# A change to a kernel

A Trainium2 kernel in raw Bass. Each change is traced through the code before it is run; then its result is given, and at the end why.

## The inputs

From the reference program:

~~~python
kernel_name = 'mk_adj_preln_d2_adj_r2_984c3d'
~~~

The reference program's inputs, by name, type and shape:

~~~text
x: float32 [32, 256, 128]
adj: float32 [256, 256]
L0_gnn_W1: float32 [256, 128]
L0_gnn_b1: float32 [256]
L0_gnn_g1: float32 [256]
L0_gnn_be1: float32 [256]
L0_gnn_W2: float32 [128, 256]
L0_gnn_b2: float32 [128]
L0_gnn_g2: float32 [128]
L0_gnn_be2: float32 [128]
L1_gnn_Wg0: float32 [128, 128]
L1_gnn_bg0: float32 [128]
L1_gnn_Wg1: float32 [128, 128]
L1_gnn_bg1: float32 [128]
L1_gnn_Wih: float32 [4, 512, 128]
L1_gnn_Whh: float32 [4, 512, 128]
L1_gnn_bih: float32 [4, 512]
L1_gnn_bhh: float32 [4, 512]
~~~

## The kernel

This version passes the check below. Parts that the changes do not touch are left out, as marked.

~~~python
import concourse.bass as bass
from concourse import mybir
from contextlib import ExitStack
F32 = mybir.dt.float32
F32R = mybir.dt.float32r
ALU = mybir.AluOpType
ACT = mybir.ActivationFunctionType
AX = mybir.AxisListType
P = 128
KIB = 1024
def gnn_lstm_kernel(nc, x, adj, W1, b1, g1, be1, W2, b2, g2, be2,
                    Wg0, bg0, Wg1, bg1, Wih, Whh, bih, bhh, out):
    B, N, D = x.shape
    TT = N // P
    HH = W1.shape[0] // P
    GB = 4
    NG = B // GB
    GC = GB * N
    BANK = 512
    CHUNKS = NG // 2
    CB = 2 * GB
    SKIP = Wih.shape[0]
    GATES = Wih.shape[1] // P
    RG = TT * GB
    EPS = 1e-5
    R_B1, R_G1, R_BE1 = 0, HH, 2 * HH
    R_B2, R_G2, R_BE2 = 3 * HH, 3 * HH + 1, 3 * HH + 2
    R_BIH = 3 * HH + 3
    R_BHH = R_BIH + SKIP * GATES
    R_BG = R_BHH + SKIP * GATES
    ROWS = R_BG + 2
    ctx = ExitStack()
    with ctx:
# ... lines 34 to 41 left out
        NMAT = 2 * SKIP - 1
# ... lines 43 to 46 left out
        z1 = at("z1", [P, HH, NG, GC], F32, AT_Z)
        h_hi = at("h_hi", [P, CHUNKS, CB * N], F32R, AT_Z)
        h_lo = at("h_lo", [P, CHUNKS, CB * N], F32R, AT_Z + 32 * KIB)
        z2 = at("z2", [P, NG, GC], F32, AT_Z2)
        agg_hi = at("agg_hi", [P, 2, GC], F32R, AT_Z2)
        agg_lo = at("agg_lo", [P, 2, GC], F32R, AT_Z2 + 8 * KIB)
        ones = at("ones", [P, P], F32, AT_Z2 + 16 * KIB)
# ... lines 54 to 59 left out
        w1_hi = at("w1_hi", [P, HH, P], F32R, AT_Z2 + 22 * KIB)
        w1_lo = at("w1_lo", [P, HH, P], F32R, AT_Z2 + 23 * KIB)
        adj_t = at("adj_t", [P, TT, N], F32, AT_Z2 + 24 * KIB)
# ... lines 63 to 75 left out
        g_hi = at("g_hi", [P, 2, GC], F32R, AT_Z2 + 8 * KIB)
        g_lo = at("g_lo", [P, 2, GC], F32R, AT_R + 8 * KIB)
        gate = at("gate", [P, SLOTS, GATES, BANK], F32, AT_Y)
        st1 = at("st1", [P, HH, 2 * NG, 6], F32, AT_R + 15 * KIB)
        st2 = at("st2", [P, 2 * NG, 6], F32, AT_Y)
        st_f = at("st_f", [P, HH, 5, 6], F32, AT_R + 15 * KIB + 768)
        HALF_COUNT = (NG - 2) * GC / 2
        w2_t = at("w2_t", [P, HH, P], F32, AT_R + 14 * KIB)
        raw_a = at("raw_a", [P, TT, N], F32, AT_Z + 48 * KIB)
        a_norm = at("a_norm", [P, TT, N], F32, AT_Z + 50 * KIB)
        raw_1 = at("raw_1", [P, HH, D], F32, AT_Z + 52 * KIB)
        ahat_t = at("ahat_t", [P, TT, N], F32, AT_Z + 54 * KIB)
        lnst1 = at("lnst1", [P, CHUNKS, 2 * RG, 6], F32, AT_Z + 60 * KIB)
        lnt1 = at("lnt1", [P, CHUNKS, 6, 2 * RG], F32, AT_Z + 62 * KIB)
        w1_t = at("w1_t", [P, HH, P], F32, AT_Z + 56 * KIB)
        s_t = at("s_t", [P, 2, GC], F32, AT_S)
        adj_f = at("adj_f", [P, TT, N], F32, AT_S + 12 * KIB)
        agg_t = at("agg_t", [P, 2, GC], F32, AT_Z2)
        raw_l = at("raw_l", [P, NMAT, GATES, D], F32, AT_R)
# ... lines 95 to 101 left out
        adj_hi = sb("adj_hi", [P, TT, N], F32R)
        adj_lo = sb("adj_lo", [P, TT, N], F32R)
# ... lines 104 to 106 left out
        bias_rows = sb("bias_rows", [P, 2, N])
        vec = sb("vec", [P, ROWS])
# ... lines 109 to 113 left out
        bnt = sb("bnt", [P, 4, HH])
# ... lines 115 to 118 left out
        rstd1 = sb("rstd1", [P, CHUNKS, 2 * RG])
        shift1 = sb("shift1", [P, CHUNKS, 2 * RG])
        rstd = sb("rstd", [P, 2, RG])
        shift = sb("shift", [P, 2, RG])
        ps = ctx.enter_context(nc.psum_tensor("ps", [P, 8, BANK], F32))
        def both(first):
            return ps[:, first:first + 2, :].rearrange("p a c -> p (a c)")
        def sem(name):
            return ctx.enter_context(nc.semaphore(name))
        ld_adj, ld_w1, ld_w, ld_vec, ld_lstm = (sem(n) for n in ("ld_adj", "ld_w1", "ld_w", "ld_vec", "ld_lstm"))
        EARLY = 3
        LOADS = [(0, GB // 2), (GB // 2, GB // 2), (GB, GB)] + [(c * CB, CB) for c in range(1, CHUNKS)]
        ld_x = [sem(f"ld_x{n}") for n in range(len(LOADS))]
        BATCHES = [(g * GB, GB) for g in range(EARLY, 4)] + [(c * CB, CB) for c in range(2, CHUNKS)]
        FIRST_STATS = 2 * EARLY + len(BATCHES)
        FIRST_TILES = NG + EARLY
        FIRST_TAILS = NG - EARLY
# ... lines 136 to 141 left out
        vec_ps, w2_ps, w2_sb = sem("vec_ps"), sem("w2_ps"), sem("w2_sb")
        early_ps, early_sb = sem("early_ps"), sem("early_sb")
        w1_whole, ahat_whole = sem("w1_whole"), sem("ahat_whole")
        rs_ps = sem("rs_ps")
        rs_read = sem("rs_read")
# ... lines 147 to 149 left out
        wl_ps, wl_head, wl_done = sem("wl_ps"), sem("wl_head"), sem("wl_done")
        step = sem("step")
# ... lines 152 to 156 left out
        z1_ps, z1_sb = sem("z1_ps"), sem("z1_sb")
        last_ps, last_read, vec_read = sem("last_ps"), sem("last_read"), sem("vec_read")
        bn1_ready, bn2_ready = sem("bn1_ready"), sem("bn2_ready")
        hid_ready, z2_ps, z2_sb = sem("hid_ready"), sem("z2_ps"), sem("z2_sb")
# ... lines 161 to 165 left out
        u_ps, u_head, u_tail = sem("u_ps"), sem("u_head"), sem("u_tail")
        h_ps, h_head, h_tail = sem("h_ps"), sem("h_head"), sem("h_tail")
        gates_ps = sem("gates_ps")
        gates_sb = sem("gates_sb")
        c_ready, tc_ready, h_done = sem("c_ready"), sem("tc_ready"), sem("h_done")
        even_ready, odd_ready = sem("even_ready"), sem("odd_ready")
        out_ps, row_ready, whole_rows = sem("out_ps"), sem("row_ready"), sem("whole_rows")
        out_done = sem("out_done")
        ACT_TILES = RG // 4
# ... lines 175 to 180 stand in the diff
        def half_tiles(v, h):
            return v[:, :, h * HB:(h + 1) * HB, :]
        def batch_rows(first, graphs):
            return slice(first % CB // GB * RG, (first % CB + graphs) // GB * RG)
        def half_of_group(v, h):
            return half_tiles(v.rearrange("p (t b d) -> p t b d", t=TT, b=GB), h)
        STEPS = []
        for w in range(1, SKIP + 1):
            windows = N // w
            parts = -(-windows * CB // BANK)
            for part in range(parts):
                first, end = (-(-windows * k // parts) for k in (part, part + 1))
                for s in range(w):
                    STEPS.append((w, s, part if w == 3 else first, end - first))
# ... lines 195 to 218 left out
        final_unit = (CHUNKS - 1, LAST)
        UNIT, PIECE, ROW_BANK = {}, {}, {}
# ... lines 221 to 247 left out
        def columns(half):
            return slice(half * (BANK // 2), (half + 1) * (BANK // 2))
# ... lines 250 to 253 left out
        def cell_of(c, n):
            w, s, first, count = STEPS[n]
# ... lines 256 to 260 left out
        def by_node(bank):
            return both(bank).rearrange("p (b t) -> p t b", b=GB)
        def seq(t, c, w, s, first, count):
            if w == 1:
                return t[:, c, first * CB:(first + count) * CB].rearrange("p (t b) -> p t b", b=CB)
            node, every = first * w + s, w if w % 2 else w // 2
# ... lines 267 to 272 left out
        def _(sp):
            def load_x(n):
                first, graphs = LOADS[n]
                sp.dma_start(x_row[:, first:first + graphs, :, :],
                             x[first:first + graphs, :, :].rearrange("b (p t) d -> p b t d", t=TT)).then_inc(ld_x[n], 16)
# ... lines 278 to 286 left out
            for w in range(SKIP):
                sp.dma_start(raw_l[:, w, :, :], Wih[w].rearrange("(q p) d -> p q d", p=P)).then_inc(ld_lstm, 16)
            for w in range(1, SKIP):
                sp.dma_start(raw_l[:, SKIP + w - 1, :, :], Whh[w].rearrange("(q p) d -> p q d", p=P)).then_inc(ld_lstm, 16)
            for row, v in ((R_B1, b1), (R_G1, g1), (R_BE1, be1)):
                sp.dma_start(raw_v[row:row + HH, :], v.rearrange("(k p) -> k p", p=P)).then_inc(ld_vec, 16)
            for row, v in ((R_B2, b2), (R_G2, g2), (R_BE2, be2)):
                sp.dma_start(raw_v[row:row + 1, :], v.rearrange("(k p) -> k p", p=P)).then_inc(ld_vec, 16)
            for row, v in ((R_BG, bg0), (R_BG + 1, bg1)):
# ... lines 296 to 298 left out
            for c, t, half in PIECE:
                rows = slice(c * CB + half * GB, c * CB + (half + 1) * GB)
# ... lines 301 to 305 left out
        def _(pool):
# ... lines 307 to 310 left out
            pool.memset(ones[:, :], 1.0).then_inc(const_ready, 1)
            pool.memset(powers[:, :], -0.5).then_inc(const_ready, 1)
            pool.memset(st_f[:, :, 0, 0:4:3], HALF_COUNT).then_inc(const_ready, 1)
            pool.wait_ge(const_ready, 4)
            links = {"value": 0}
            def link(instruction):
                links["value"] = links["value"] + 1
                instruction.then_inc(pstep, 1)
                pool.wait_ge(pstep, links["value"])
            def root(n, dst, v):
                pool.wait_ge(var_ready, n + 1)
                pool.tensor_tensor(dst, v, powers[:, 0:v.shape[-1]], ALU.pow).then_inc(root_ready, 1)
            def layernorm_stats(n, stats, temps, rstd_, shift_, tiles):
# ... lines 324 to 330 left out
                pool.tensor_tensor(sq, diff, diff, ALU.mult)
                pool.tensor_scalar(less_mean2, mean2, -1.0, None, ALU.mult)
                link(pool.tensor_scalar(v4, both_, 4.0 / D, 4.0 * EPS, ALU.mult, ALU.add))
# ... lines 334 to 337 left out
                pool.tensor_tensor(shift_, less_mean2, half_r, ALU.mult)
                pool.tensor_scalar(rstd_, half_r, 2.0, None, ALU.mult).then_inc(stat_ready, 1)
                pool.wait_ge(stat_ready, n + 1)
            def normalise(dst, n, g, rstd_, shift_, tails):
# ... lines 342 to 345 left out
                for m in range(RG - ACT_TILES):
                    t, b = divmod(m, GB)
                    last = pool.tensor_scalar(dst[:, k, t, b, :], x_row[:, g * GB + b, t, :],
                                              rstd_[:, m:m + 1], shift_[:, m:m + 1], ALU.mult, ALU.add)
                last.then_inc(n_ready, 1)
            root(0, deg[:, 4, :], deg[:, 3, :])
            minus_half = powers[:, 0:TT * HB].rearrange("p (t b) -> p t b", b=HB)
            for g in range(EARLY):
                c, k = divmod(g, 2)
                rows = slice(k * RG, (k + 1) * RG)
                for h in range(2):
# ... lines 357 to 361 left out
                    pool.tensor_tensor(shift_, less_mean, root_, ALU.mult).then_inc(stat_ready, 1)
# ... lines 363 to 365 left out
                    for b in range(h * HB, (h + 1) * HB):
                        m = k * RG + b
                        last = pool.tensor_scalar(normed[:, k, 0, b, :], x_row[:, g * GB + b, 0, :],
                                                  rstd1[:, c, m:m + 1], shift1[:, c, m:m + 1], ALU.mult, ALU.add)
                    last.then_inc(n_ready, 1)
            for n, (first, graphs) in enumerate(BATCHES):
                c, rows = first // CB, batch_rows(first, graphs)
                half_r, v4, less_mean2 = (lnt1[:, c, t, rows] for t in (2, 4, 5))
                pool.wait_ge(st_ready, 2 * EARLY + n + 1)
                link(pool.tensor_tensor(half_r, v4, powers[:, 0:v4.shape[-1]], ALU.pow))
                pool.tensor_tensor(shift1[:, c, rows], less_mean2, half_r, ALU.mult)
                pool.tensor_scalar(rstd1[:, c, rows], half_r, 2.0, None, ALU.mult).then_inc(stat_ready, 1)
                pool.wait_ge(stat_ready, 2 * EARLY + n + 1)
# ... lines 379 to 386 stand in the diff
                pool.wait_ge(st_ready, FIRST_STATS + 2 * g + h + 1)
                link(pool.tensor_tensor(root_, v, minus_half, ALU.pow))
                pool.tensor_tensor(shift_, less_mean, root_, ALU.mult).then_inc(stat_ready, 1)
                pool.wait_ge(stat_ready, FIRST_STATS + 2 * g + h + 1)
                pool.wait_ge(y_ready, whole(g))
                for b in range(h * HB, (h + 1) * HB):
                    last = pool.tensor_scalar(normed2[:, g, 0, b, :], x_row[:, g * GB + b, 0, :],
                                              rstd[:, g, b:b + 1], shift[:, g, b:b + 1], ALU.mult, ALU.add)
                last.then_inc(n_ready, 1)
            for g in range(2, NG):
# ... lines 397 to 402 left out
        def _(pe):
            def three(dst, w_hi, w_lo, m_hi, m_lo, start, stop):
                pe.matmul(dst, w_hi, m_hi, start=start, stop=False, skip_group_check=True)
                pe.matmul(dst, w_hi, m_lo, start=False, stop=False, skip_group_check=True)
                return pe.matmul(dst, w_lo, m_hi, start=False, stop=stop, skip_group_check=True)
            def aggregate(k, a_hi, a_lo, done, graphs=range(GB)):
                for b in graphs:
                    for m in range(TT):
                        rows = slice((m * GB + b) * D, (m * GB + b + 1) * D)
                        last = three(ps[:, 2 * k + b // 2, (b % 2) * N:(b % 2 + 1) * N], s_hi[:, k, rows], s_lo[:, k, rows],
                                     a_hi[:, m, :], a_lo[:, m, :], m == 0 and b % 2 == 0, m == TT - 1)
                last.then_inc(done, 1)
            def early_aggregate(g):
                k = g % 2
                for h in range(2):
# ... lines 418 to 420 left out
                    for b in range(h * HB, (h + 1) * HB):
                        for m in range(TT):
                            rows = slice((m * GB + b) * D, (m * GB + b + 1) * D)
                            last = pe.matmul(ps[:, 2 * k + h, (b % 2) * N:(b % 2 + 1) * N], s_t[:, k, rows], ahat_t[:, m, :],
                                             start=m == 0 and b % 2 == 0, stop=m == TT - 1, skip_group_check=True)
                    last.then_inc(early_ps, 1)
            def early_product(g):
                for c in range(2):
                    cols = slice(c * BANK, (c + 1) * BANK)
                    pe.wait_ge(early_sb, 2 * g + c + 1)
                    for hh in range(HH):
                        if g:
                            pe.wait_ge(z1_sb, 2 * (g - 1) + hh + 1)
                        last = pe.matmul(ps[:, 4 + 2 * hh + c, :], w1_t[:, hh, :], agg_t[:, g % 2, cols],
# ... lines 435 to 437 left out
            def weights_1(g, hh, c):
                cols = slice(c * BANK, (c + 1) * BANK)
                return three(ps[:, 4 + 2 * hh + c, :], w1_hi[:, hh, :], w1_lo[:, hh, :],
                             agg_hi[:, g % 2, cols], agg_lo[:, g % 2, cols], True, True)
# ... lines 442 to 448 left out
            def first_product(g):
                pe.wait_ge(agg_tail, g - EARLY + 1)
                for hh in range(HH):
                    pe.wait_ge(z1_sb, 2 * (g - 1) + hh + 1)
                    for c in range(2):
                        last = weights_1(g, hh, c)
                    last.then_inc(z1_ps, 1)
            pe.wait_ge(const_ready, 3)
            pe.wait_ge(ld_adj, 16)
            for t in range(TT):
                for n in range(TT):
                    last = pe.matmul(ps[:, 7, t:t + 1], raw_a[:, n, t:N:TT], ones[:, 0:1], start=n == 0, stop=n == TT - 1)
            last.then_inc(sums_ps, 1)
            for m in range(TT):
                for n in range(TT):
                    last = pe.transpose(ps[:, 0, m * N + n * P:m * N + (n + 1) * P],
                                        raw_a[:, n, m:N:TT], ident[:, :])
            last.then_inc(adj_ps, 1)
            pe.wait_ge(scaled, 1)
            for m in range(TT):
                for n in range(TT):
                    last = pe.transpose(ps[:, 4 + m, n * P:(n + 1) * P],
                                        a_norm[:, n, m:N:TT], ident[:, :])
# ... lines 472 to 487 left out
            for g in range(EARLY, NG - 2):
                aggregate_1(g + 1)
                first_product(g)
            aggregate_1(NG - 1)
            pe.wait_ge(agg_tail, NG - 1 - EARLY)
            pe.wait_ge(ld_vec, 16 * 10)
            pe.transpose(ps[:, 1, 0:ROWS], raw_v[:, :], ident[0:ROWS, 0:ROWS]).then_inc(vec_ps, 1)
            pe.wait_ge(ld_w, 48)
# ... lines 496 to 522 stand in the diff
                    pe.wait_ge(hid_ready, HH * (2 * i + k) + hh + 2)
                    for c in range(2):
                        last = pe.matmul(ps[:, 4 + 2 * k + c, :], w2_t[:, hh, :],
# ... lines 526 to 541 stand in the diff
            pe.wait_ge(z2_sb, NG)
            pe.wait_ge(hid_ready, HH * NG + 1)
            for c in range(2):
                for hh in range(HH):
                    last = pe.matmul(ps[:, 6 + c, :], w2_t[:, hh, :], z1[:, hh, NG - 1, c * BANK:(c + 1) * BANK],
                                     start=hh == 0, stop=hh == HH - 1, skip_group_check=True)
                last.then_inc(z2_ps, 1)
            pe.wait_ge(wl_done, 4)
            transpose_lstm(range(4, NMAT))
            def rows_again(k, bank):
                for t in range(TT):
                    for b in range(GB):
                        last = pe.transpose(ps[:, bank + t, b * D:(b + 1) * D],
                                            y_col[:, k, b * N + t * P:b * N + (t + 1) * P], ident[:, :])
                last.then_inc(y_ps, 1)
            for k, h in ((k, h) for k in range(2) for h in range(2)):
# ... lines 558 to 560 left out
                for t in range(TT):
                    for b in range(HB):
                        first = (h * HB + b) * N + t * P
                        last = pe.transpose(ps[:, (4, 2)[k] + h, (t * HB + b) * D:(t * HB + b + 1) * D],
                                            y_col[:, k, first:first + P], ident[:, :])
                last.then_inc(y_ps, 1)
            def first_aggregate(k, h):
                pe.wait_ge(n_act, FIRST_TILES + 2 * k + h + 1)
                pe.wait_ge(n_head, FIRST_TILES + 2 * k + h + 1)
                for b in range(h * HB, (h + 1) * HB):
                    for m in range(TT):
                        rows = slice((m * GB + b) * D, (m * GB + b + 1) * D)
                        last = pe.matmul(ps[:, 2 * k + h, (b % 2) * N:(b % 2 + 1) * N], s_t[:, k, rows], adj_f[:, m, :],
                                         start=m == 0 and b % 2 == 0, stop=m == TT - 1, skip_group_check=True)
                last.then_inc(agg2_ps, 1)
            def rows_first(g, bank):
                pe.wait_ge(y_ready, whole(g))
                rows_again(g % 2, bank)
# ... lines 579 to 586 left out
            def first_weights(i, k):
                pe.wait_ge(seeded_1, 2 * i + k + 1)
                for c in range(2):
                    pe.wait_ge(agg2_tail, 2 * (2 * i + k) + c + 1)
                    dst = ps[:, 4 + 2 * k + c, :]
                    cols = slice(c * BANK, (c + 1) * BANK)
                    three(dst, wg_hi[:, :], wg_lo[:, :], g_hi[:, k, cols], g_lo[:, k, cols],
                          False, True).then_inc(r_ps, 1)
            def second_weights(i, k, rows_of):
                if rows_of:
                    pe.wait_ge(x1_ready, whole(rows_of))
                for n in range(GB * TT):
                    if n % 4 == 0:
                        pe.wait_ge(r_sb, 2 * (2 * i + k) + n // 4 + 1)
                    cols = slice(n * P, (n + 1) * P)
                    dst = ps[:, 2 * k + n // 4, (n % 4) * P:(n % 4 + 1) * P]
                    last = pe.matmul(dst, r_t[:, k, cols], wg_1[:, :], start=True, stop=True)
                    if n % 4 == 3:
                        last.then_inc(u_ps, 1)
            def second_aggregate(i, k, graphs=range(GB)):
                pe.wait_ge(seeded_2, 2 * i + k + 1)
                for b in graphs:
                    if b % 2 == 0:
                        pe.wait_ge(u_tail, 2 * (2 * i + k) + b // 2 + 1)
                    for m in range(TT):
                        cols = slice(b * N + m * P, b * N + (m + 1) * P)
                        last = three(ps[:, 4 + 2 * k + b // 2, (b % 2) * N:(b % 2 + 1) * N],
                                     g_hi[:, k, cols], g_lo[:, k, cols],
# ... lines 615 to 640 left out
            pe.wait_ge(z2_sb, 2 + NG)
# ... lines 642 to 646 left out
            pe.wait_ge(wl_done, NMAT)
# ... lines 648 to 668 left out
            def last_unit():
                c, n = final_unit
                w, s, first, count = STEPS[n]
# ... lines 672 to 686 left out
            def unit(c, n, within):
                w, s, first, count = STEPS[n]
                u = UNIT[c, n]
                cols = count * CB
                x_hi, x_lo = (seq(t, c, w, s, first, count) for t in (h_hi, h_lo))
                if w == 1:
                    pe.wait_ge(h_tail, 2 + (2 * c + 2 if u < 2 else NG))
                    if u == 1:
                        pe.wait_ge(h_tail, 2 + NG - 1)
# ... lines 696 to 711 left out
            def whole_rows_out(c, t, half):
                bank = ROW_BANK[c, t, half]
# ... lines 714 to 723 left out
            def rows_out(c, t, half):
# ... lines 725 to 729 left out
                bank = ROW_BANK[c, t, half]
# ... lines 731 to 743 left out
            def next_unit(c, n, within):
                unit(c, n, within)
                u = UNIT[c, n]
                for f in gates_of(n):
                    bank = bank_of(u, f)
# ... lines 749 to 759 left out
        def _(act):
# ... lines 761 to 794 left out
            def early_aggregate_out(g, h):
                cols = slice(h * BANK, (h + 1) * BANK)
                act.wait_ge(early_ps, 2 * g + h + 1)
                act.activation(agg_t[:, g % 2, cols], ps[:, 2 * (g % 2) + h, :], ACT.Copy).then_inc(early_sb, 1)
            def aggregate_head(g):
                act.wait_ge(agg_ps, g - EARLY + 1)
                act.activation(agg_hi[:, g % 2, :], both(2 * (g % 2)), ACT.Copy).then_inc(agg_head, 1)
            def hidden(g):
                for hh in range(HH):
                    act.wait_ge(z1_ps, 2 * g + hh + 1)
                    act.activation(z1[:, hh, g, :], both(4 + 2 * hh), ACT.Copy).then_inc(z1_sb, 1)
            def next_rows_1(g):
                c, k = divmod(g, 2)
                batch = [n for n, (first, graphs) in enumerate(BATCHES) if first <= g * GB < first + graphs][0]
# ... lines 809 to 813 left out
                rows = slice(k * RG, (k + 1) * RG)
# ... lines 815 to 821 left out
            for m in range(TT):
                last = act.activation(adj_t[:, m, :], ps[:, 0, m * N:(m + 1) * N], ACT.Copy)
# ... lines 824 to 826 left out
            act.activation(ahat_t[:, 0, :], ps[:, 4, 0:N], ACT.Identity, scale=dinv[:, 0:1]).then_inc(ahat_whole, 1)
# ... lines 828 to 831 left out
            act.activation(w1_t[:, :, :].rearrange("p k c -> p (k c)"), ps[:, 6, 0:HH * P], ACT.Copy).then_inc(w1_whole, 1)
# ... lines 833 to 839 left out
            act.activation(w1_hi[:, :, :], w1_t[:, :, :], ACT.Copy).then_inc(w1_head, 1)
            act.wait_ge(ahat_whole, TT)
            act.activation(ahat_hi[:, :, :], ahat_t[:, :, :], ACT.Copy).then_inc(ahat_head, 1)
# ... lines 843 to 848 left out
            hidden(EARLY - 2)
            next_rows_1(EARLY)
            for h in range(2):
                early_aggregate_out(EARLY - 1, h)
            next_rows_1(EARLY + 1)
            for g in range(EARLY, NG):
                aggregate_head(g)
                if g == EARLY:
# ... lines 857 to 886 stand in the diff
            def batchnormed(i, k):
                act.wait_ge(y_ps, whole(2 * i + k - 2))
                if 2 * i + k == NG - 1:
                    act.wait_ge(z2_sb, 2 + NG)
                act.activation(y_col[:, k, :], z2[:, 2 * i + k, :], ACT.Identity,
                               bias=sh_a[:, 2:3], scale=sc_a[:, 2:3]).then_inc(y_ready, 1)
            def tanh_c(c, n):
                w, s, first, count = STEPS[n]
                u, cols = UNIT[c, n], count * CB
                act.wait_ge(c_ready, u + 1)
                act.activation(gate[:, u % SLOTS, 2, 0:cols], cell_of(c, n), ACT.Tanh).then_inc(tc_ready, 1)
            def last_gates_in(before):
# ... lines 899 to 902 left out
                def taken(f, half):
                    act.wait_ge(gates_ps, gate_half_at(f, half))
                    col = (w - 1) * GATES + f
                    act.activation(g_[:, f, columns(half)], ps[:, half_bank(f, half), 0:BANK // 2],
                                   ACT.Tanh if f == 2 else ACT.Sigmoid,
                                   bias=lbias[:, col:col + 1]).then_inc(gates_sb, 1)
                def whole_rows_in(c, t, half):
                    act.wait_ge(out_ps, PIECE[c, t, half] + 1)
                    rows = x_row[:, c * CB + half * GB:c * CB + (half + 1) * GB, t, :]
                    act.activation(rows, ps[:, ROW_BANK[c, t, half], :].rearrange("p (b d) -> p b d", b=GB),
                                   ACT.Copy).then_inc(whole_rows, 1)
# ... lines 914 to 929 left out
            def gates_in(c, n, before):
                w, s, first, count = STEPS[n]
                cols, u = count * CB, UNIT[c, n]
                if u >= SLOTS:
                    act.wait_ge(h_done, u - SLOTS + 1)
                for f in gates_of(n):
                    act.wait_ge(gates_ps, GATE_AT[u, f])
                    col = (w - 1) * GATES + f
                    act.activation(gate[:, u % SLOTS, f, 0:cols], ps[:, bank_of(u, f), 0:cols],
# ... lines 939 to 942 left out
            def aggregated_head(i, k):
                act.wait_ge(agg2_ps, whole(2 * i + k))
                for c in range(2):
                    act.activation(g_hi[:, k, c * BANK:(c + 1) * BANK], ps[:, 2 * k + c, :], ACT.Copy).then_inc(agg2_head, 1)
            def first_aggregated_head(k, c):
                act.wait_ge(y_ready, whole(2 + k))
                act.wait_ge(agg2_ps, 2 * k + c + 1)
                act.activation(g_hi[:, k, c * BANK:(c + 1) * BANK], ps[:, 2 * k + c, :], ACT.Copy).then_inc(agg2_head, 1)
            def first_weights_out(i, k):
                for c in range(2):
                    act.wait_ge(r_ps, 2 * (2 * i + k) + c + 1)
                    act.activation(r_t[:, k, c * BANK:(c + 1) * BANK], ps[:, 4 + 2 * k + c, :], ACT.Relu).then_inc(r_sb, 1)
            def seed(layer, k, done):
                act.activation(both(4 + 2 * k).rearrange("p (b t) -> p b t", b=GB),
                               bias_rows[:, layer, :].unsqueeze(1).broadcast_to((P, GB, N)), ACT.Copy).then_inc(done, 1)
# ... lines 958 to 966 left out
            def second_weights_head(i, k):
                for c in range(2):
                    act.wait_ge(u_ps, 2 * (2 * i + k) + c + 1)
                    act.activation(g_hi[:, k, c * BANK:(c + 1) * BANK], ps[:, 2 * k + c, :], ACT.Copy).then_inc(u_head, 1)
# ... lines 971 to 1004 left out
            def first_batchnormed(k, h):
                cols = slice(h * BANK, (h + 1) * BANK)
                act.activation(y_col[:, k, cols], z2[:, k, cols], ACT.Identity,
# ... lines 1008 to 1024 left out
            act.activation(z2[:, NG - 1, :], both(6), ACT.Copy).then_inc(z2_sb, 1)
# ... lines 1026 to 1055 left out
            for i in range(1, CHUNKS):
                graph_layers(i, i + 1 < CHUNKS, i + 3 < CHUNKS)
# ... lines 1058 to 1068 left out
        def _(dve):
            for s in (z2_sb, h_tail):
                dve.sem_inc(s, 2)
            links = {"value": 0}
            def link(instruction):
                links["value"] = links["value"] + 1
                instruction.then_inc(step, 1)
                dve.wait_ge(step, links["value"])
# ... lines 1077 to 1082 left out
                                         scalar=0.0, in1=s_hi[:, k, :].bitcast(F32), op0=ALU.max,
                                         op1=ALU.subtract).then_inc(n_tail, 1)
            def row_stats(i, k):
                for t in range(TT):
                    for b in range(GB):
                        last = dve.bn_stats(lnst[:, k, t * GB + b, :], x_row[:, i * CB + (k * GB + b), t, :])
                last.then_inc(st_ready, 1)
            def batchnorm_affine(n, stats, first, width, rows, done):
                for k, s in enumerate(stats):
# ... lines 1092 to 1098 stand in the diff
                link(dve.tensor_tensor(mu, mean, bias, ALU.add))
                link(dve.tensor_tensor(d, bias, mu, ALU.subtract))
                if n == 1:
                    dve.tensor_copy(w2_t[:, :, :], ps[:, 1, P:P + HH * P].rearrange("p (k c) -> p k c", k=HH)).then_inc(w2_sb, 1)
                dve.wait_ge(root_ready, n + 1)
                link(dve.tensor_tensor(scale, root, gamma, ALU.mult))
                if width == 1:
                    dve.scalar_tensor_tensor(out=shift_, in0=d, scalar=scale, in1=beta, op0=ALU.mult,
                                             op1=ALU.add).then_inc(done, 1)
                else:
                    link(dve.tensor_tensor(d, d, scale, ALU.mult))
                    dve.tensor_tensor(shift_, d, beta, ALU.add).then_inc(done, 1)
            def row_tiles(g, graphs):
                ready = [n for n, (first, count) in enumerate(LOADS) if first <= g * GB + graphs[0] < first + count][0]
                dve.wait_ge(ld_x[ready], 16)
                c, k = divmod(g, 2)
                for b in graphs:
                    for t in range(TT):
                        last = dve.bn_stats(lnst1[:, c, k * RG + t * GB + b, :], x_row[:, g * GB + b, t, :])
# ... lines 1118 to 1120 left out
            def early_affine(g, h):
                c, k = divmod(g, 2)
                rows = slice(k * RG, (k + 1) * RG)
# ... lines 1124 to 1128 left out
                dve.tensor_scalar(half_rows(lnt1[:, c, 5, rows], h), mean, -1.0, None, ALU.mult)
                dve.tensor_scalar(half_rows(lnt1[:, c, 4, rows], h), var, EPS, None, ALU.add).then_inc(st_ready, 1)
            def w1_parts():
                dve.wait_ge(w1_head, 1)
                dve.tensor_tensor(w1_lo[:, :, :], w1_t[:, :, :], w1_hi[:, :, :].bitcast(F32), ALU.subtract).then_inc(w1_ready, 1)
# ... lines 1134 to 1136 left out
            def batch_stats(n):
                first, graphs = BATCHES[n]
                for g in range(first // GB, (first + graphs) // GB):
                    last = row_tiles(g, range(GB))
                link(last)
                c, rows = first // CB, batch_rows(first, graphs)
# ... lines 1143 to 1148 left out
                dve.tensor_tensor(sq, diff, diff, ALU.mult)
                dve.tensor_scalar(less_mean2, mean2, -1.0, None, ALU.mult)
                link(dve.tensor_scalar(v4, both_, 4.0 / D, 4.0 * EPS, ALU.mult, ALU.add))
                dve.tensor_tensor(v4, v4, sq, ALU.add).then_inc(st_ready, 1)
            def aggregate_tail(g):
                dve.wait_ge(agg_head, g - EARLY + 1)
                dve.tensor_tensor(agg_lo[:, g % 2, :], both(2 * (g % 2)), agg_hi[:, g % 2, :].bitcast(F32),
                                  ALU.subtract).then_inc(agg_tail, 1)
            def hidden_stats(g):
                for hh in range(HH):
                    dve.wait_ge(z1_sb, 2 * g + hh + 1)
                    for c in range(2):
                        dve.bn_stats(st1[:, hh, 2 * g + c, :],
                                     z1[:, hh, g, c * BANK:(c + 1) * BANK]).then_inc(step, 1)
                        links["value"] = links["value"] + 1
# ... lines 1164 to 1167 left out
            for t in range(TT):
                last = dve.tensor_tensor(ahat_t[:, t, 0:P], raw_a[:, t, t:N:TT], ident[:, :], ALU.mult)
# ... lines 1170 to 1177 left out
            for t in range(TT):
                block_ = raw_a[:, t, t:N:TT]
# ... lines 1180 to 1182 left out
            for t in range(TT):
                last = dve.tensor_scalar(a_norm[:, t, :], raw_a[:, t, :], dinv[:, t:t + 1], None, ALU.mult)
# ... lines 1185 to 1187 left out
            dve.tensor_scalar(ahat_t[:, 1, :], ps[:, 5, 0:N], dinv[:, 1:2], None, ALU.mult).then_inc(ahat_whole, 1)
# ... lines 1189 to 1200 left out
            for g in range(EARLY, NG - 1):
                aggregate_tail(g)
                if g + 2 < NG:
                    rows_tail(normed, EARLY + g + 2, g % 2)
                hidden_stats(g - 1)
            dve.wait_ge(step, links["value"])
            for hh in range(HH):
                last = dve.bn_aggr(mv[:, hh, :], st1[:, hh, 0:2 * (NG - 2), :])
            link(last)
            dve.wait_ge(const_ready, 5)
            dve.tensor_copy(st_f[:, :, 0, 1:5:3], mv[:, 0:HH, 0:1].broadcast_to((P, HH, 2)))
            link(dve.tensor_scalar(st_f[:, :, 0, 2:6:3], mv[:, 0:HH, 1:2].broadcast_to((P, HH, 2)), HALF_COUNT, None, ALU.mult))
            dve.wait_ge(vec_ps, 1)
            dve.wait_ge(w2_ps, 1)
            dve.tensor_copy(vec[:, :], ps[:, 1, 0:ROWS]).then_inc(vec_read, 1)
# ... lines 1216 to 1235 stand in the diff
            dve.tensor_copy(adj_f[:, :, :], adj_t[:, :, :])
            dve.wait_ge(ld_w, 48)
            split(wg_hi[:, :], wg_lo[:, :], raw_g[:, 0, :])
            dve.tensor_copy(wg_1[:, :], raw_g[:, 1, :])
            def lstm_tail(n, bank):
                dve.wait_ge(wl_head, n + 1)
# ... lines 1242 to 1267 stand in the diff
                dve.wait_ge(y_ps, whole(2 * i + k))
                g4 = x_row[:, bass.ds(i * CB + k * GB, GB), :, :].rearrange("p b t d -> p t b d")
                dve.tensor_tensor(g4, ps[:, bank:bank + 2, :].rearrange("p t (b d) -> p t b d", b=GB), g4,
                                  ALU.add).then_inc(x1_ready, 1)
            def first_half_group(k, h):
                n = 2 * k + h
                dve.wait_ge(y_ps, n + 1)
                rows = x_row[:, k * GB + h * HB:k * GB + (h + 1) * HB, :, :].rearrange("p b t d -> p t b d")
                link(dve.tensor_tensor(rows, ps[:, (4, 2)[k] + h, :].rearrange("p (t b d) -> p t b d", t=TT, b=HB), rows, ALU.add))
                tiles = [t * GB + b for t in range(TT) for b in range(h * HB, (h + 1) * HB)]
                for m in tiles:
                    last = dve.bn_stats(lnst[:, k, m, :], x_row[:, k * GB + m % GB, m // GB, :])
# ... lines 1280 to 1285 left out
                dve.tensor_scalar(half_rows(lnt[:, k, 5, :], h), mean, -1.0, None, ALU.mult)
                dve.tensor_scalar(half_rows(lnt[:, k, 4, :], h), var, EPS, None, ALU.add).then_inc(st_ready, 1)
            def first_aggregated_tail(k, c):
                cols = slice(c * BANK, (c + 1) * BANK)
                dve.wait_ge(agg2_head, 2 * k + c + 1)
                dve.tensor_tensor(g_lo[:, k, cols], ps[:, 2 * k + c, :], g_hi[:, k, cols].bitcast(F32),
                                  ALU.subtract).then_inc(agg2_tail, 1)
            def aggregated_tail(i, k):
                for c in range(2):
                    cols = slice(c * BANK, (c + 1) * BANK)
                    dve.wait_ge(agg2_head, 2 * (2 * i + k) + c + 1)
                    dve.tensor_tensor(g_lo[:, k, cols], ps[:, 2 * k + c, :], g_hi[:, k, cols].bitcast(F32),
                                      ALU.subtract).then_inc(agg2_tail, 1)
            def second_weights_tail(i, k):
                for c in range(2):
                    cols = slice(c * BANK, (c + 1) * BANK)
                    dve.wait_ge(u_head, 2 * (2 * i + k) + c + 1)
                    dve.tensor_tensor(g_lo[:, k, cols], ps[:, 2 * k + c, :], g_hi[:, k, cols].bitcast(F32),
# ... lines 1304 to 1337 left out
            lstm_tail(6, ps[:, LSTM_BANK[6], :])
# ... lines 1339 to 1359 left out
            for i in range(1, CHUNKS):
                graph_layers(i, i + 1 < CHUNKS, i < CHUNKS - 2)
            def count(instruction):
                links["value"] = links["value"] + 1
                instruction.then_inc(step, 1)
                return links["value"]
            def result(c, n):
                w, s, first, count = STEPS[n]
                return gate[:, UNIT[c, n] % SLOTS, 3, 0:count * CB]
            def h_product(c, n):
# ... lines 1370 to 1372 left out
                if n == LAST:
                    odd = sum_odd[c % 3][:, 1:P:2, :]
                    dve.tensor_tensor(odd, o_.rearrange("p (t b) -> p t b", b=CB), tc_.rearrange("p (t b) -> p t b", b=CB),
                                      ALU.mult).then_inc(h_done, 1)
                    return None
                return count(dve.tensor_tensor(o_, o_, tc_, ALU.mult))
            def h_parts(c, n):
                w, s, first, windows = STEPS[n]
# ... lines 1381 to 1384 left out
            def head_of(c, n, h_there):
                hi, lo, h_ = h_parts(c, n)
                dve.wait_ge(step, h_there)
                return count(dve.tensor_copy(hi, h_))
            def tail_of(c, n, head_there):
                hi, lo, h_ = h_parts(c, n)
                dve.wait_ge(step, head_there)
# ... lines 1392 to 1414 left out
            def last_unit(before):
# ... lines 1416 to 1420 left out
                def new_cell(half, kept):
                    dve.wait_ge(step, kept)
# ... lines 1423 to 1432 left out
                def half_product(half):
                    dve.wait_ge(tc_ready, u + 1 + half)
                    odd = sum_odd[c % 3][:, 1:P:2, half * GB:(half + 1) * GB]
                    dve.tensor_tensor(odd, of_gate(3, half), of_gate(2, half),
                                      ALU.mult).then_inc(h_done, 1)
# ... lines 1438 to 1448 left out
            for kind, *which in ORDER:
# ... lines 1450 to 1456 left out
                w, s, first, windows = STEPS[n]
                cols, u = windows * CB, UNIT[c, n]
# ... lines 1459 to 1466 left out
                if s == 0:
                    dve.tensor_tensor(c_, i_, g_, ALU.mult).then_inc(c_ready, 1)
# ... lines 1469 to 1480 left out
                if s:
                    dve.wait_ge(step, kept_there)
# ... lines 1483 to 1505 left out
~~~

## The check

Each version is built for the chip and then run in the instruction-level simulator with its race detector on. The run must end, and the outputs must be finite and agree with the reference within bounds. A version can fail by a data race, a semaphore race, a deadlock, NaN or inf, wrong values, a read of memory that it has not written, or a refusal by the build. The simulator fills memory that was never written with NaN and refuses most reads of bytes that still belong to an earlier tile. The race detector takes semaphore waits and drains, with what follows from them, as order. Queue order serves between TensorE's matmuls and transposes, except in the row-tile case below; on another engine it does not order a compute instruction's write after an earlier compute instruction's read, whatever the distance. It also counts as data races, when nothing orders them, two engines on one PSUM bank and 32-partition quadrant, reads included; two matmuls from different row tiles of one tiling mode into one bank and quadrant; and two Pool instructions in which different Q7 cores both read or both write the same 16 partitions, the cores being counted from each operand's start partition. A wait on an engine's compute instruction covers its earlier compute instructions. Most reads of SBUF or PSUM bytes last written under another tensor's name are refused, padding included.

## Change 1, to the kernel above

~~~diff
--- before.py
+++ after.py
@@ -175,6 +175,8 @@
         def whole(g):
             return 2 * g + 2 if g < 2 else g + 3
         LSTM_BANK = {4: 3, 5: 0, 6: 1}
+        LAST_BANK = {(NG - 2, 0): 4, (NG - 1, 0): 6, (NG - 2, 1): 4, (NG - 1, 1): 2}
+        EARLY_BANK = {0: 6, 1: 0}
         HB = GB // 2
         def half_rows(v, h):
             return v.rearrange("p (t b) -> p t b", b=GB)[:, :, h * HB:(h + 1) * HB]
@@ -379,8 +381,9 @@
                 for g in range(first // GB, (first + graphs) // GB):
                     rows = slice(g % 2 * RG, (g % 2 + 1) * RG)
                     normalise(normed, EARLY + g, g, rstd1[:, c, rows], shift1[:, c, rows], max(0, g - 2 - EARLY + 1))
-            root(1, bnt[:, 1, 0:HH], bnt[:, 0, 0:HH])
-            root(2, bnt[:, 1, 0:1], bnt[:, 0, 0:1])
+            for hh in range(HH):
+                root(1 + hh, bnt[:, 1, hh:hh + 1], bnt[:, 0, hh:hh + 1])
+            root(1 + HH, bnt[:, 1, 0:1], bnt[:, 0, 0:1])
             for g, h in ((g, h) for g in range(2) for h in range(2)):
                 v, less_mean = (half_rows(lnt[:, g, t, :], h) for t in (4, 5))
                 root_, shift_ = half_rows(rstd[:, g, :], h), half_rows(shift[:, g, :], h)
@@ -496,27 +499,24 @@
             for k in range(HH):
                 last = pe.transpose(ps[:, 1, P + k * P:P + (k + 1) * P], raw_2[:, k * P:(k + 1) * P], ident[:, :])
             last.then_inc(w2_ps, 1)
-            first_product(NG - 2)
+            def last_weights(g, hh):
+                for c in range(2):
+                    cols = slice(c * BANK, (c + 1) * BANK)
+                    three(ps[:, LAST_BANK[g, hh] + c, :], w1_hi[:, hh, :], w1_lo[:, hh, :],
+                          agg_hi[:, g % 2, cols], agg_lo[:, g % 2, cols], True, True).then_inc(last_ps, 1)
+            pe.wait_ge(z1_sb, 2 * (NG - 3) + 1)
+            last_weights(NG - 2, 0)
             pe.wait_ge(agg_tail, NG - EARLY)
-            for hh in range(HH):
-                pe.wait_ge(z1_sb, 2 * (NG - 2) + hh + 1)
-                for c in range(2):
-                    weights_1(NG - 1, hh, c).then_inc(last_ps, 1)
+            pe.wait_ge(z1_sb, 2 * (NG - 3) + 2)
+            last_weights(NG - 1, 0)
+            pe.wait_ge(z1_sb, 2 * (NG - 2) + 1)
+            last_weights(NG - 2, 1)
+            last_weights(NG - 1, 1)
             def transpose_lstm(matrices):
                 for n in matrices:
                     for q in range(GATES):
                         last = pe.transpose(ps[:, LSTM_BANK.get(n, n), q * P:(q + 1) * P], raw_l[:, n, q, :], ident[:, :])
                     last.then_inc(wl_ps, 1)
-            pe.wait_ge(ld_lstm, 16 * NMAT)
-            transpose_lstm((0, 2, 3))
-            pe.wait_ge(vec_read, 1)
-            pe.wait_ge(w2_sb, 1)
-            transpose_lstm((1,))
-            pe.wait_ge(z1_sb, 2 * NG)
-            pe.wait_ge(last_read, 2 * HH)
-            for m in range(TT):
-                last = pe.matmul(ps[:, 7, 0:N], ones[:, :], adj_t[:, m, :], start=m == 0, stop=m == TT - 1)
-            last.then_inc(rs_ps, 1)
             def second_product(i, k):
                 pe.wait_ge(z2_sb, 2 * i + k + 1)
                 for hh in range(HH):
@@ -526,16 +526,36 @@
                                          z1[:, hh, 2 * i + k, c * BANK:(c + 1) * BANK],
                                          start=hh == 0, stop=hh == HH - 1, skip_group_check=True)
                 last.then_inc(z2_ps, 1)
-            pe.wait_ge(z2_sb, 1)
-            for hh in range(HH):
+            def early_second(g, hh):
                 for c in range(2):
-                    pe.wait_ge(hid_ready, c + 1 if hh == 0 else HH + 1)
-                    last = pe.matmul(ps[:, 4 + c, :], w2_t[:, hh, :], z1[:, hh, 0, c * BANK:(c + 1) * BANK],
+                    if hh == 0:
+                        pe.wait_ge(hid_ready, 2 * HH - 1 if g else c + 1)
+                    else:
+                        pe.wait_ge(hid_ready, 2 * HH + 2 * g + c)
+                    last = pe.matmul(ps[:, EARLY_BANK[g] + c, :], w2_t[:, hh, :], z1[:, hh, g, c * BANK:(c + 1) * BANK],
                                      start=hh == 0, stop=hh == HH - 1, skip_group_check=True)
-            last.then_inc(z2_ps, 1)
+                if hh == HH - 1:
+                    last.then_inc(z2_ps, 1)
+            pe.wait_ge(z1_sb, 2 * NG - 2)
+            early_second(0, 0)
+            pe.wait_ge(vec_read, 1)
+            pe.wait_ge(w2_sb, 1)
+            early_second(1, 0)
+            early_second(0, 1)
+            early_second(1, 1)
+            pe.wait_ge(z1_sb, 2 * NG - 1)
+            second_product(1, 0)
+            pe.wait_ge(z1_sb, 2 * NG)
+            for m in range(TT):
+                last = pe.matmul(ps[:, 3, 0:N], ones[:, :], adj_t[:, m, :], start=m == 0, stop=m == TT - 1)
+            last.then_inc(rs_ps, 1)
+            pe.wait_ge(ld_lstm, 16 * NMAT)
+            pe.wait_ge(z2_sb, 4)
+            transpose_lstm((0, 1, 2))
+            second_product(1, 1)
             pe.wait_ge(rs_read, 1)
-            second_product(0, 1)
-            with pe.Fori(1, CHUNKS - 1) as i:
+            transpose_lstm((3,))
+            for i in range(2, CHUNKS - 1):
                 for k in range(2):
                     second_product(i, k)
             second_product(CHUNKS - 1, 0)
@@ -857,30 +877,40 @@
                     hidden(g - 1)
                 if g + 2 < NG:
                     next_rows_1(g + 2)
-                if g > EARLY:
+                if EARLY < g < NG - 1:
                     hidden(g - 1)
-            for hh in range(HH):
-                act.wait_ge(last_read, 2 * hh + 2)
-                act.activation(z1[:, hh, NG - 1, :], both(4 + 2 * hh), ACT.Copy).then_inc(z1_sb, 1)
+            def last_hidden(g, hh):
+                act.wait_ge(last_ps, 4 * hh + 2 * (g - NG + 2) + 2)
+                act.activation(z1[:, hh, g, :], both(LAST_BANK[g, hh]), ACT.Copy).then_inc(z1_sb, 1)
+            last_hidden(NG - 2, 0)
+            act.wait_ge(last_read, 2)
+            last_hidden(NG - 1, 0)
             def lstm_head(n, bank):
-                act.wait_ge(wl_ps, max(n + 1, CHUNKS))
+                act.wait_ge(wl_ps, n + 1)
                 act.activation(wl_hi[:, n, :, :].rearrange("p q c -> p (q c)"), bank, ACT.Copy).then_inc(wl_head, 1)
             def hidden_relu(g, hh, cols):
                 v = z1[:, hh, g, cols]
                 act.activation(v, v, ACT.Relu, bias=sh_a[:, hh:hh + 1], scale=sc_a[:, hh:hh + 1]).then_inc(hid_ready, 1)
             act.wait_ge(bn1_ready, 1)
+            act.wait_ge(z1_sb, 2 * NG - 2)
             for c in range(2):
                 hidden_relu(0, 0, slice(c * BANK, (c + 1) * BANK))
-            hidden_relu(0, 1, slice(0, GC))
-            for hh in range(HH):
-                hidden_relu(1, hh, slice(0, GC))
-            lstm_head(0, ps[:, 0, :])
+            hidden_relu(1, 0, slice(0, GC))
+            act.wait_ge(last_read, 4)
+            last_hidden(NG - 2, 1)
+            act.wait_ge(bn1_ready, 2)
+            for g in range(2):
+                for c in range(2):
+                    hidden_relu(g, 1, slice(c * BANK, (c + 1) * BANK))
+            act.wait_ge(last_read, 6)
+            last_hidden(NG - 1, 1)
             act.wait_ge(z1_sb, 2 * NG)
             for i in range(1, CHUNKS):
                 for k in range(2):
                     for hh in range(HH):
                         hidden_relu(2 * i + k, hh, slice(0, GC))
-                lstm_head(i, ps[:, i, :])
+                lstm_head(i - 1, ps[:, i - 1, :])
+            lstm_head(CHUNKS - 1, ps[:, CHUNKS - 1, :])
             for n in range(CHUNKS, NMAT):
                 lstm_head(n, ps[:, LSTM_BANK[n], :])
             act.wait_ge(bn2_ready, 1)
@@ -1092,7 +1122,8 @@
                     last = dve.bn_aggr(mv[:, first + k, :], s)
                 link(last)
                 mean, var = mv[:, first:first + width, 0], mv[:, first:first + width, 1]
-                v, root, mu, d = (bnt[:, t, 0:width] for t in range(4))
+                at_ = first % HH
+                v, root, mu, d = (bnt[:, t, at_:at_ + width] for t in range(4))
                 scale, shift_ = sc_a[:, first:first + width], sh_a[:, first:first + width]
                 dve.tensor_scalar(v, var, EPS, None, ALU.add).then_inc(var_ready, 1)
                 bias, gamma, beta = (vec[:, r:r + width] for r in rows)
@@ -1216,20 +1247,20 @@
             dve.wait_ge(vec_read, 1)
             aggregate_tail(NG - 1)
             for hh in range(HH):
-                dve.wait_ge(z1_sb, 2 * (NG - 2) + hh + 1)
-                for c in range(2):
-                    dve.bn_stats(st_f[:, hh, 1 + c, :], z1[:, hh, NG - 2, c * BANK:(c + 1) * BANK])
-            for hh in range(HH):
-                for c in range(2):
-                    dve.wait_ge(last_ps, 2 * hh + c + 1)
-                    dve.bn_stats(st_f[:, hh, 3 + c, :], ps[:, 4 + 2 * hh + c, :]).then_inc(last_read, 1)
-            dve.wait_ge(last_read, 2 * HH)
-            batchnorm_affine(1, [st_f[:, hh, :, :] for hh in range(HH)], 0, HH, (R_B1, R_G1, R_BE1), bn1_ready)
-            dve.wait_ge(rs_ps, 1)
-            for layer in range(2):
-                last = dve.tensor_scalar(bias_rows[:, layer, :], ps[:, 7, 0:N], vec[:, R_BG + layer:R_BG + layer + 1], None,
-                                         ALU.mult)
-            last.then_inc(rs_read, 1)
+                for g in range(NG - 2, NG):
+                    for c in range(2):
+                        tuple_ = st_f[:, hh, 2 * (g - NG + 2) + c + 1, :]
+                        if (g, hh) == (NG - 2, 0):
+                            dve.wait_ge(z1_sb, 2 * g + 1)
+                            dve.bn_stats(tuple_, z1[:, hh, g, c * BANK:(c + 1) * BANK]).then_inc(step, 1)
+                        else:
+                            dve.wait_ge(last_ps, 4 * hh + 2 * (g - NG + 2) + c + 1)
+                            dve.bn_stats(tuple_, ps[:, LAST_BANK[g, hh] + c, :]).then_inc(last_read, 1)
+                if hh == 0:
+                    links["value"] = links["value"] + 2
+                    dve.wait_ge(step, links["value"])
+                dve.wait_ge(last_read, 4 * hh + 2)
+                batchnorm_affine(1 + hh, [st_f[:, hh, :, :]], hh, 1, (R_B1 + hh, R_G1 + hh, R_BE1 + hh), bn1_ready)
             dve.tensor_tensor(lbias[:, :], vec[:, R_BIH:R_BIH + SKIP * GATES], vec[:, R_BHH:R_BHH + SKIP * GATES], ALU.add)
             dve.tensor_copy(ident_r[:, :], ident[:, :])
             split(adj_hi[:, :, :], adj_lo[:, :, :], adj_t[:, :, :])
@@ -1242,26 +1273,35 @@
                 dve.tensor_tensor(wl_lo[:, n, :, :].rearrange("p q c -> p (q c)"), bank,
                                   wl_hi[:, n, :, :].rearrange("p q c -> p (q c)").bitcast(F32),
                                   ALU.subtract).then_inc(wl_done, 1)
-            def second_out(i, k):
+            def second_out(i, k, bank):
                 dve.wait_ge(z2_ps, 2 * i + k + 1)
-                dve.tensor_copy(z2[:, 2 * i + k, :], both(4 + 2 * k)).then_inc(z2_sb, 1)
+                dve.tensor_copy(z2[:, 2 * i + k, :], both(bank)).then_inc(z2_sb, 1)
                 dve.wait_ge(z2_sb, 2 + 2 * i + k + 1)
                 for c in range(2):
                     dve.bn_stats(st2[:, 2 * (2 * i + k) + c, :],
                                  z2[:, 2 * i + k, c * BANK:(c + 1) * BANK]).then_inc(step, 1)
-            with dve.Fori(0, CHUNKS - 1) as i:
-                second_out(i, 0)
-                lstm_tail(i, ps[:, i, :])
-                second_out(i, 1)
+            for g in range(2):
+                second_out(0, g, EARLY_BANK[g])
+            for i in range(1, CHUNKS - 1):
+                second_out(i, 0, 4)
+                if i == 1:
+                    dve.wait_ge(rs_ps, 1)
+                    for layer in range(2):
+                        last = dve.tensor_scalar(bias_rows[:, layer, :], ps[:, 3, 0:N], vec[:, R_BG + layer:R_BG + layer + 1], None,
+                                                 ALU.mult)
+                    last.then_inc(rs_read, 1)
+                lstm_tail(i - 1, ps[:, i - 1, :])
+                second_out(i, 1, 6)
+            lstm_tail(CHUNKS - 2, ps[:, CHUNKS - 2, :])
             lstm_tail(CHUNKS - 1, ps[:, CHUNKS - 1, :])
-            second_out(CHUNKS - 1, 0)
+            second_out(CHUNKS - 1, 0, 4)
             for c in range(2):
                 dve.wait_ge(z2_ps, NG + c)
                 dve.bn_stats(st2[:, 2 * NG - 2 + c, :], ps[:, 6 + c, :]).then_inc(last_stats, 1)
             links["value"] = links["value"] + NG * 2 - 2
             dve.wait_ge(step, links["value"])
             dve.wait_ge(last_stats, 2)
-            batchnorm_affine(2, [st2[:, :, :]], HH, 1, (R_B2, R_G2, R_BE2), bn2_ready)
+            batchnorm_affine(1 + HH, [st2[:, :, :]], HH, 1, (R_B2, R_G2, R_BE2), bn2_ready)
             for n in range(4, 6):
                 lstm_tail(n, ps[:, LSTM_BANK[n], :])
             def add_rows(i, k, bank):
~~~

### Trace

1. The diff in order.
- Names: `LAST_BANK` and `EARLY_BANK` (PSUM banks).
- Pool: the root for BN1 is split into `root(1)` and `root(2)`, with BN2 as `root(1 + HH)`; touches `bnt`, `var_ready`, `root_ready`.
- PE: `first_product(NG - 2)` and the last product become four `last_weights` calls (`last_ps`, banks 2 to 7). The LSTM transposes and row sums move later. `early_second` handles groups 0 and 1 in banks 6/7 and 0/1. A Python loop replaces the Fori.
- ACT: the final `hidden` is dropped from the loop. `last_hidden` and a new order of `hidden_relu` follow (`z1_sb`, `hid_ready`), and `lstm_head` moves.
- DVE: `at_` column in `bnt`; BN1 runs per `hh`; `second_out` takes a bank; the row sums are read from bank 3.

2. Sizes. `LSTM_BANK` names matrices 4, 5 and 6, and `NMAT = 2 * SKIP - 1`, so SKIP is 4 and NMAT 7. The old transposes of 0 to 3 with `max(n + 1, CHUNKS)` give CHUNKS = 4 and NG = 8. HH and TT are 2, GC is 1024. `z2_sb` starts at 2 through `dve.sem_inc(s, 2)`.

3. `last_ps` and `last_read`. PE issues (6,0), (7,0), (6,1), (7,1), so `last_ps` reaches 2, 4, 6, 8. ACT waits `4 * hh + 2 * (g - NG + 2) + 2`, which gives exactly those values. DVE's per-column waits give 3,4 for (7,0), 5,6 for (6,1) and 7,8 for (7,1). `last_read` becomes 2, 4, 6, and ACT waits 2, 4, 6 before reading the same banks, so ACT and DVE do not meet on one bank. The counts agree.

4. Are the banks free before the last products? `hidden(5)` takes `z1_sb` to 11 and 12. (6,0) into 4/5 waits 11; (7,0) into 6/7 waits 12. (6,1) into 4/5 waits 13, which is `last_hidden(6,0)`; DVE reads that group from `z1` in SBUF. (7,1) goes into 2/3, where the aggregate of group 7 lay; `pe.wait_ge(agg_tail, NG - EARLY)` covers both its readers. Closed.

5. BN1 per half. DVE fills `st_f` tuples 1,2 (group 6) and 3,4 (group 7). For `hh == 0` two instructions increment `step`, and `links["value"] + 2` is awaited. The `last_read` wait is 2, then 6. `var_ready` goes 2, 3, 4, matched by roots 1, 2, 3 with `n + 1`. Columns `first % HH` are 0, 1, 0, the same ones Pool uses. Does BN2's reuse of column 0 overwrite `d` while BN1's `scalar_tensor_tensor` reads it? Links waited on within `batchnorm_affine(2, ...)` come later on DVE, and a wait covers the engine's earlier instructions. Closed.

6. `w2_t` before `early_second(0, 0)`. PE waits `w2_sb` only after that call. The call first waits `hid_ready >= 1`, which ACT reaches after `bn1_ready >= 1`, and DVE copies `w2_t` at `n == 1` ahead of the link on `scale` that precedes that increment. The order carries through. Bank 1 is overwritten by `early_second(1, 0)` only after `vec_read` and `w2_sb`. Closed.

7. `hid_ready` for groups 0 and 1. ACT's new order: group 0, `hh` 0, two columns (1, 2); group 1, `hh` 0, whole (3); then `hh` 1 in columns for both groups (4, 5, 6, 7). PE waits 1, 2; then `2 * HH - 1` = 3; then `2 * HH + 2 * g + c` = 4, 5 and 6, 7. These agree.

8. `hid_ready` for group 2 on. The old order made 2 + 1 + 2 = 5 increments for groups 0 and 1, so group 2 with `hh` 0 was increment 6. The line in `second_product`, which the diff leaves alone, reads `pe.wait_ge(hid_ready, HH * (2 * i + k) + hh + 2)`: 4 + 0 + 2 = 6 for (1, 0). In the new order groups 0 and 1 make 7 increments, so group 2's two are 8 and 9, while PE waits 6 and 7. For group 3 they are 10 and 11 against waits 8 and 9. For group 7 they are 18 and 19 against `pe.wait_ge(hid_ready, HH * NG + 1)`, which is 17.

9. Does some other wait order it? Before `second_product(1, 0)` PE waits `z1_sb, 2 * NG - 1` = 15, which is `last_hidden(6, 1)`. ACT does that before any group 1, `hh` 1 relu. Inside, `z2_sb >= 3` means `second_out(0, 0)` on DVE, which needs `z2_ps` 1 and so only `hid_ready` 5. PE has already met `hid_ready >= 7` in `early_second(1, 1)`. None of these reaches increment 8.

10. The accesses themselves. ACT's `hidden_relu(2, 0, slice(0, GC))` reads and writes `z1[:, 0, 2, :]` in place. It comes after `last_hidden(7, 1)` and `act.wait_ge(z1_sb, 2 * NG)`, with no wait on PE's second product. PE's `z1[:, hh, 2 * i + k, ...]` reads the same bytes at `hh` 0. PE may arrive first and take the values before normalisation. The engines synchronise only through semaphores, as the Trainium skill's architecture page states, so the read and the write are unordered on every schedule.

11. Remaining places. Bank 4 for group 2 is free: `z1_sb` 15 covers ACT's read of (6,1), which followed `last_read` 4. Banks 6/7 for `early_second(0, 0)` are covered by `z1_sb` 14, and bank 3 for the row sums by `z1_sb` 16. Transposes into 0, 1, 2 follow `z2_sb` 4 and `z1_sb` 16, and bank 3 follows `rs_read`. `z2` group 0 overlays `agg_hi`, but its write waits `z2_ps` 1, after all `last_weights` on PE; the tensor-engine page of the Trainium skill says matmuls complete in order. `ones` and `adj_t` are overwritten by `z2` groups 4 and 6, after the row-sum matmul.

12. A cycle? PE's `rs_read` needs DVE past `second_out(1, 0)`, which needs only `second_product(1, 0)` and the row sums, both earlier on PE. ACT's `lstm_head(0)` waits `wl_ps` 1, which PE reaches after `z2_sb` 4. No cycle appears. The SP waits stand in lines left out and are not judged.

13. Weighing. The waits in `second_product` and in the final product were sized for 5 early increments, while the new order makes 7. The first conflict is the PE read of `z1[:, 0, 2, :]` against ACT's in-place relu, present on every schedule. Wrong values could follow from the same fault, but the race detector meets it at the access. The forecast is a data race.

Verdict before the run: it fails with a data race (chance of passing: 3 in 100).

### Result

The version failed with a data race.

~~~text
RaceCondition: Single-core race (core 0)
READ(z1_50) without proper synchronization with prior op WRITE(z1_50) which is Activation instruction #74, but this READ is only synchronized with Activation instructions through #72.
Prior Instruction I-3337 : ACT Activation wait:S[z1_sb]>=16 out=[dt.float32@z1_50_set+2048:[[16384, 128], [1, 1024]]] in=[dt.float32@z1_50_set+2048:[[16384, 128], [1, 1024]], dt.float32@sh_a_110_set:[[3, 128], [1, 1]], dt.float32@sc_a_109_set:[[3, 128], [1, 1]], 0] func=ActivationFunctionType.Relu  update:S[hid_ready]++1
Current Instruction I-798 :  PE Matmult wait:S[hid_ready]>=6 out=[dt.float32@ps_set+2048:[[4096, 128], [1, 512]]] in=[dt.float32@z1_50_set+2048:[[16384, 128], [1, 512]], dt.float32@w2_t_86_set:[[256, 128], [1, 128]]] start_tensor_calc=True stop_tensor_calc=False tile_size=(128, 128) tile_position=(0, 0) 
~~~

## Trying a fix

Step 8 found this. The message's Matmult I-798 waits `hid_ready` >= 6 and reads `z1` at group 2, `hh` 0, whose in-place Relu I-3337 supplies increment 8. Seven early increments replaced five, so both printed later waits, in `second_product` and before the final product, need two more.

~~~diff
--- before.py
+++ after.py
@@ -521,5 +521,5 @@
                 pe.wait_ge(z2_sb, 2 * i + k + 1)
                 for hh in range(HH):
-                    pe.wait_ge(hid_ready, HH * (2 * i + k) + hh + 2)
+                    pe.wait_ge(hid_ready, HH * (2 * i + k) + hh + 4)
                     for c in range(2):
                         last = pe.matmul(ps[:, 4 + 2 * k + c, :], w2_t[:, hh, :],
@@ -561,5 +561,5 @@
             second_product(CHUNKS - 1, 0)
             pe.wait_ge(z2_sb, NG)
-            pe.wait_ge(hid_ready, HH * NG + 1)
+            pe.wait_ge(hid_ready, HH * NG + 3)
             for c in range(2):
                 for hh in range(HH):
~~~

Group 2 now waits 8 and 9, group 3 waits 10 and 11, and the final product waits 19, the last increment made, so no wait exceeds the supply. The longer waits close no cycle: ACT reaches the Relus of groups 2 and 3 before `lstm_head(0)`, and the later heads need transposes that PE issues without them. The remaining risk is a second fault in the reordered banks or in left-out lines that the first race hid. Chance of passing: 83 in 100.

The patched version passed the check.

The pass confirms the waits of 8 and 9 for group 2. The raise to 19 was not tested alone, and the patched version was not run on a chip. The patch cures the fault and gives up nothing of the change. The forecast's "transposes that PE issues without them" is false: matrices 0 to 2 follow `second_product(1, 0)`, and matrix 3 follows `second_product(1, 1)`. Those Relus precede the heads on ACT, so no cycle forms.

## Why change 1 failed

A wait on a counted semaphore orders a read after a write only if its value cannot be reached without an increment that the write makes or that is ordered after the write. This follows from the code's counting, and the message applies it. Before the change the offset `+ 2` in `second_product` named each Relu's own increment exactly. A chip would be exposed too: the Trainium skill's architecture page says engines synchronise only through semaphores.

The trace in hindsight. Step 8 decided it, and it holds. Step 9 closed the other orderings, since PE's earlier wait of 7 is still below 8, and step 10 named the pair that the race detector reported. Group 7's wait of 17, which step 8 also listed, was not reported by the run. The patched version passes with the code of steps 3 to 7, 11 and 12 unchanged, which supports their closings in the simulator. Step 12 left the SP waits unjudged because their lines are left out.

To carry over. When a change splits or reorders instructions that increment a counted semaphore, recount the total before each later wait, including waits such as those in `second_product` that the diff leaves untouched.
